# A change to a kernel

A Trainium2 kernel in raw Bass. Each change is traced through the code before it is run; then its result is given, and at the end why.

## The inputs

From the reference program:

~~~python
kernel_name = 'mk_flamingo_gated_d4_seqx_r8_2ff7d9'
~~~

The reference program's inputs, by name, type and shape:

~~~text
x: float32 [4, 512, 128]
ctx_1024: float32 [4, 154, 128]
mask_BxSxS2_bf0: bool [4, 512, 154]
g_xattn: float32 [4]
g_ffn: float32 [4]
L0_xattn_ln1_g: float32 [128]
L0_xattn_ln1_b: float32 [128]
L0_xattn_ln2_g: float32 [128]
L0_xattn_ln2_b: float32 [128]
L0_xattn_Wq: float32 [128, 1024]
L0_xattn_Wkv: float32 [128, 2048]
L0_xattn_Wo: float32 [1024, 128]
L0_ffn_gate_w: float32 [8, 128]
L0_ffn_gate_b: float32 [8]
L0_ffn_expert_bias: float32 [8]
L0_ffn_w1: float32 [8, 128, 512]
L0_ffn_b1: float32 [8, 512]
L0_ffn_w2: float32 [8, 512, 128]
L0_ffn_b2: float32 [8, 128]
L1_xattn_Wq: float32 [128, 128]
L1_xattn_bq: float32 [128]
L1_xattn_Wk: float32 [128, 128]
L1_xattn_bk: float32 [128]
L1_xattn_Wv: float32 [128, 128]
L1_xattn_bv: float32 [128]
L1_ffn_in_proj_w: float32 [384, 128]
L1_ffn_in_proj_b: float32 [384]
L1_ffn_out_w: float32 [128, 128]
L1_ffn_out_b: float32 [128]
L1_ffn_ln1_g: float32 [128]
L1_ffn_ln1_b: float32 [128]
L1_ffn_router_w: float32 [8, 128]
L1_ffn_router_b: float32 [8]
L1_ffn_w1: float32 [8, 128, 128]
L1_ffn_b1: float32 [8, 128]
L1_ffn_w2: float32 [8, 128, 128]
L1_ffn_b2: float32 [8, 128]
L1_ffn_ln2_g: float32 [128]
L1_ffn_ln2_b: float32 [128]
L2_xattn_Wq: float32 [128, 128]
L2_xattn_bq: float32 [128]
L2_xattn_Wk: float32 [128, 128]
L2_xattn_bk: float32 [128]
L2_xattn_Wv: float32 [128, 128]
L2_xattn_bv: float32 [128]
L2_xattn_Wo: float32 [128, 128]
L2_xattn_bo: float32 [128]
L2_ffn_w1_w: float32 [512, 128]
L2_ffn_w1_s: float32 [512]
L2_ffn_w2_w: float32 [512, 128]
L2_ffn_w2_s: float32 [512]
L2_ffn_h1_w: float32 [512, 512]
L2_ffn_h1_s: float32 [512]
L2_ffn_h2_w: float32 [512, 512]
L2_ffn_h2_s: float32 [512]
L2_ffn_w3_w: float32 [128, 512]
L2_ffn_w3_s: float32 [128]
L3_xattn_qkv_w: float32 [384, 128]
L3_xattn_qkv_b: float32 [384]
L3_xattn_sa_out_w: float32 [128, 128]
L3_xattn_sa_out_b: float32 [128]
L3_xattn_in_proj_w: float32 [384, 128]
L3_xattn_in_proj_b: float32 [384]
L3_xattn_mha_out_w: float32 [128, 128]
L3_xattn_mha_out_b: float32 [128]
L3_xattn_lin1_w: float32 [512, 128]
L3_xattn_lin1_b: float32 [512]
L3_xattn_lin2_w: float32 [128, 512]
L3_xattn_lin2_b: float32 [128]
L3_xattn_ln1_g: float32 [128]
L3_xattn_ln1_b: float32 [128]
L3_xattn_ln2_g: float32 [128]
L3_xattn_ln2_b: float32 [128]
L3_xattn_ln3_g: float32 [128]
L3_xattn_ln3_b: float32 [128]
L3_ffn_sim_matrix: float32 [128, 16]
L3_ffn_gates: float32 [16]
L3_ffn_q_proj: float32 [16, 128, 64]
L3_ffn_k_proj: float32 [16, 128, 64]
L3_ffn_v_proj: float32 [16, 128, 64]
L3_ffn_o_proj: float32 [16, 64, 128]
~~~

## The kernel

This version passes the check below. Parts that the changes do not touch are left out, as marked.

~~~python
from contextlib import ExitStack
import numpy as np
import concourse.bass as bass
from concourse import mybir
ALU = mybir.AluOpType
ACT = mybir.ActivationFunctionType
F32 = mybir.dt.float32
BF16 = mybir.dt.bfloat16
U8 = mybir.dt.uint8
I32 = mybir.dt.int32
U16 = mybir.dt.uint16
AX_X = mybir.AxisListType.X
P = 128
BATCH, SEQ, CTX = 4, 512, 154
TOKENS = BATCH * SEQ
TILES = TOKENS // P
QT = SEQ // P
# ... lines 18 to 26 left out
PAIRS = H0 // 2
# ... lines 28 to 43 left out
WEIGHTS = [
    {
# ... lines 46 to 48 left out
        "wo": (1024, lambda i: _kt(i["L0_xattn_Wo"])),
# ... lines 50 to 69 left out
    {
        "wq": (P, lambda i: i["L2_xattn_Wq"].T), "wk": (P, lambda i: i["L2_xattn_Wk"].T),
        "wv": (P, lambda i: i["L2_xattn_Wv"].T), "wo": (P, lambda i: i["L2_xattn_Wo"].T),
# ... lines 73 to 106 left out
    at, out = 0, {}
# ... lines 108 to 141 left out
    for part in range(3):
# ... lines 143 to 149 left out
SUBS = BATCH * PAIRS * 2 * QT
UNITS = SUBS // 4
GROUPS0 = BATCH * PAIRS
ONCE = {"similarity": "router_steps", "router_gate": "router_steps", "square": "router_steps", "squares": "router_steps",
        "bq_scaled": "filled", "bv_wide": "filled", "clear_shift": "filled", "context_rest": "filled", "ones": "filled",
        "clear": "filled", "tokens": "filled", "four_times": "filled", "wo_low": "filled", "mixed_low": "low_b", "summed": "router_steps", "ranked": "routed",
        "places": "placed", "tile_stats": "ve", "gathered": "low_b", "padded": "router_steps", "relative": "router_steps", "delta": "router_steps",
        "mix": "router_steps", "gates": "gate_steps", "gate_exp": "gate_steps"}
# ... lines 158 to 175 left out
class Kernel:
# ... lines 177 to 198 left out
    def mark(self, name, *key, n=1):
        of = self.family(name)
        self.count[of] = self.count.get(of, 0) + n
        self.times[name] = self.times.get(name, 0) + n
        key = key or (self.times[name],)
        assert self.counting != ((name, *key) in self.value_of), (name, key)
        self.value_of[(name, *key)] = self.count[of]
        return self.s[of]
    def at(self, name, *key):
        return self.s[self.family(name)], 1 if self.counting else self.value_of[(name, *key)]
# ... lines 209 to 211 left out
    def bank(self, pe, k, *event, n=1):
        old = {}
        for i in range(k, k + n):
            if i in self.freed:
                old[self.freed[i]] = True
            self.freed[i] = event
        for name, *key in old:
            pe.wait_ge(*self.at(name, *key))
        return self.psum[:, k * BANK:(k + n) * BANK]
    def bank_of(self, k, width=BANK):
        return self.psum[:, k * BANK:k * BANK + width]
# ... lines 223 to 243 left out
    def memory(self, const_widths, const_b_widths):
        nc, d = self.nc, self.dram
        self.psum = self.ctx.enter_context(nc.psum_tensor("banks", [P, 8 * BANK], F32))
# ... lines 247 to 255 left out
        self.gates = self.sb("gates", [P, 8])
# ... lines 257 to 274 left out
        for k, (slot, base) in enumerate([("a", 0), ("b", 0), ("c", 0), ("c", 386), ("c", 386 + 2576),
# ... lines 276 to 278 left out
            self.w.append({name: self.slots[slot][:, base + a:base + a + m] for name, (a, m) in at.items()})
            self.weight_plan.append((self.slots[slot][:, base:base + n], d[f"weights{k}"]))
# ... lines 281 to 289 left out
    def x_done(self, stage, b):
        return [("x0", QT * b + QT), ("x1", b), ("x2", b), ("x3", b), ("x4", 2 * b + 1), ("x5", b),
# ... lines 292 to 298 left out
        d, mark = self.dram, self.mark
# ... lines 300 to 315 left out
    def moments(self, ve, key, src, room, n=QT, r=P):
# ... lines 317 to 344 left out
    def scale(self, ve, key, src, dst, room, n=QT, r=P, gain=None, bias=None):
# ... lines 346 to 365 left out
    def turn(self, pe, key, src, bank, norm=None, rows=P):
# ... lines 367 to 372 left out
    def turned(self, ac, key, dst, bank, width=SEQ, scale=None, shift=None):
# ... lines 374 to 378 left out
    def follow_turn(self, pe, stage, b, bank=7):
        self.turn(pe, ("follow", stage, b), self.xn[:, self.rows_of(b), :], bank, ("follow", stage, b))
    def follow_turned(self, ac, stage, b, bank=7):
# ... lines 382 to 384 left out
    def products(self, pe, out, left, right, start, stop):
        for n, (a, b) in enumerate(((0, 0), (0, 1), (1, 0))):
            m = pe.matmul(out, left(a), right(b), start=start and n == 0, stop=stop and n == 2)
        return m
    def add_to_x(self, ve, t, psum, gate, row, factor=None, op=ALU.add):
        x, g, room = self.x[:, t, :], self.gates[:, gate:gate + 1], self.scratch[:, t % 4, :]
# ... lines 391 to 399 left out
        ve.wait_ge(*self.own("ve", ve.tensor_reduce(top, values, AX_X, ALU.max)))
        ve.wait_ge(*self.own("ve", ve.tensor_tensor(hot, values, top.unsqueeze(2).to_broadcast(wide), ALU.is_equal)))
        ve.wait_ge(*self.own("ve", ve.tensor_tensor(key, hot, places, ALU.mult)))
        ve.wait_ge(*self.own("ve", ve.tensor_reduce(best, key, AX_X, ALU.max)))
# ... lines 404 to 419 left out
    def image_memory(self):
# ... lines 421 to 431 left out
        self.inverse = [self.place(4) for _ in range(2)]
        self.spread = [self.place(2, 2, D0) for _ in range(2)]
        self.neg_max = [self.place(1) for _ in range(4)]
        self.mixed = self.place(PAIRS, SEQ)
        self.probs_parts = [t.rearrange("p h t n -> p (h t n)").bitcast(BF16).rearrange("p (h t n s) -> p h t n s", h=2, t=KT0 - 1, s=2)
                            for t in self.probs_t]
        self.weights_low = self.later[:, 0:1536].bitcast(BF16)
        self.x_parts = [self.later[:, a:a + SEQ].bitcast(BF16).rearrange("p (s n) -> p s n", s=2) for a in (1536, 1536 + SEQ)]
        wide = (BATCH - 1) * CTX + 2 * P
        self.ctxn_parts = self.later[:, 1536 + 2 * SEQ:1536 + 2 * SEQ + wide].bitcast(BF16).rearrange("p (s n) -> p s n", s=2)
        self.slot = [self.psum[:, 0:2 * BANK], self.psum[:, 2 * BANK:4 * BANK]]
        self.bank_a, self.bank_b = self.psum[:, 4 * BANK:5 * BANK], self.psum[:, 5 * BANK:6 * BANK]
        self.out_bank, self.side = self.psum[:, 6 * BANK:7 * BANK], self.psum[:, 7 * BANK:8 * BANK]
    def image_chores(self, i):
        out = []
        norm = lambda at, names: {**{at + t: (names[0], t) for t in range(QT)}, at + 4: (names[1], 0), at + 5: (names[2], 0),
                                  **{at + 6 + 2 * t: (names[3], t) for t in range(QT)}}
        for b in range(1, BATCH):
            steps = {**norm(0, ("once", "once_close", "once_power", "once_scale")), **norm(14, ("again", "again_close", "again_power", "again_scale")),
                     28: ("columns", 0), 29: ("x_low", 0)}
            first = (5, 37, 8 * PAIRS + 37)[b - 1]
            if i - first in steps:
                out.append((steps[i - first][0], b, steps[i - first][1]))
        for b in range(BATCH - 1):
            steps = {**norm(0, ("measure", "measure_close", "measure_power", "scale")), 14: ("follow", 0)}
            first = 8 * PAIRS * (b + 1) + 13
            if i - first in steps:
                out.append((steps[i - first][0], b, steps[i - first][1]))
        route = i - 8 * PAIRS * (BATCH - 1) - 30
        if route in (0, 3):
            out.append((("logits", None, None, "ranks")[route], 0, 0))
        elif route in range(5, 5 + 2 * ROUTED, 2):
            out.append(("send", (route - 5) // 2, 0))
# ... lines 465 to 473 stand in the diff
        return i // 4, i // 8, i // 8 // PAIRS, i // 8 % PAIRS, i % 4 // 2, i % 2
    def image_back(self, i):
        back, part = i // 4 - 2, i % 4
        return (back, part) if 0 <= back < UNITS and part in (0, 2) else (None, 0)
    def image_parts(self, n):
        w, p = self.w[0], n % PAIRS
        high = lambda name, at: w[name][:, at:at + P].bitcast(BF16).rearrange("p (n s) -> p n s", s=2)[:, :, 1]
        low = lambda at: self.weights_low[:, at:at + P]
        return ((high("wq", p * P), low(p * P)), (high("wkv", p * P), low(1024 + p * P)),
                (high("wkv", 1024 + p * P), low(2048 + p * P)), self.x_parts[n // PAIRS % 2])
    def in_room(self, b, k):
        return self.once_room[:, 2 * b + k, :]
    def image_pe(self, pe):
        w = self.w[0]
        pe.wait_ge(*self.at("dma_const", 16))
        self.turn(pe, ("in", 0), self.xn[:, 0:QT, :], 0, ("in", 0, 1))
        pe.wait_ge(*self.at("normed", "ctx", 0))
        self.turn(pe, ("ctxn", 0), self.ctxn[:, 0:QT, :], 1)
        self.turn(pe, ("ctxn", 1), self.ctxn[:, QT:QT + 1, :], 2, ("ctx", 1), CTX_LAST)
        self.turn(pe, ("ctx", 0), self.ctx_rows[:, 0:QT, :], 3)
        self.turn(pe, ("ctx", 1), self.ctx_rows[:, QT:QT + 1, :], 6, None, CTX_LAST)
        pe.wait_ge(*self.at("dma_weights0", 16))
        for part in range(4):
            self.image_project_pe(pe, 0, part)
        for i in self.image_steps():
            for what, b, _ in self.image_chores(i):
                if what == "columns":
                    self.turn(pe, ("in", b), self.xn[:, self.rows_of(b), :], 5, ("in", b, 1))
                elif what == "follow":
                    self.follow_turn(pe, 0, b, 5)
                elif what == "logits":
# ... lines 505 to 519 stand in the diff
            if back is not None:
                self.image_weigh_pe(pe, back, ((0, 1, 2), None, (3, 4))[part])
                if part == 2:
                    pe.wait_ge(*self.at("spread", back + 1))
                    for j in (0, 1):
# ... lines 525 to 530 stand in the diff
                self.image_project_pe(pe, i // 8 + 1, i % 8 // 2)
    def image_project_pe(self, pe, n, part):
        side, b = self.side, n // PAIRS
        queries, keys, values, x = self.image_parts(n)
        if part == 0:
            pe.wait_ge(*self.at("x_low0", b))
            pe.wait_ge(*self.at("weight_low", n % PAIRS // 4, 0))
            self.bank(pe, 7, "q_low", n + 1)
            m = self.products(pe, side, lambda s: queries[s], lambda s: x[:, s, :], True, True)
        elif part == 1:
            pe.wait_ge(*self.at("weight_low", n % PAIRS // 4, 1))
            self.bank(pe, 7, "k_low", 2 * n + 1)
            m = self.products(pe, side, lambda s: keys[s], lambda s: x[:, s, :], True, True)
        elif part == 2:
            self.bank(pe, 7, "v_low", 4 * n + 3)
            if n == 0:
                pe.wait_ge(*self.at("ctxn_low", 1))
                pe.wait_ge(*self.at("padded", 1))
            pe.wait_ge(*self.at("weight_low", n % PAIRS // 4, 2))
            c, c0 = self.ctxn_parts, b * CTX
            self.products(pe, side[:, 0:CTX], lambda s: keys[s], lambda s: c[:, s, c0:c0 + CTX], True, True)
            self.products(pe, side[:, 2 * P:3 * P], lambda s: c[:, s, c0:c0 + P], lambda s: values[s], True, True)
            if n % PAIRS == 0:
                pe.wait_ge(*self.at("four_times", b))
            for h in (0, 1):
                cols = slice(64 * h, 64 * h + 64)
                m = self.products(pe, side[:, 3 * P:4 * P][:, cols], lambda s: self.ctx_last[:, s, 32 * h:32 * h + P], lambda s: values[s][:, cols], True, True)
        else:
            self.bank(pe, 7, "v_low", 4 * n + 4)
            for t in range(QT):
                m = self.products(pe, side[:, t * P:(t + 1) * P], lambda s: x[:, s, t * P:(t + 1) * P], lambda s: values[s], True, True)
        m.then_inc(self.mark("projected"))
    def in_place(self, n, h):
        return self.at(f"dma_head{n % 2}{h}", 48 * (n // 2 + 1))
    def image_scores_pe(self, pe, i):
# ... lines 566 to 574 left out
        m.then_inc(self.mark("scores"))
# ... lines 576 to 591 left out
    def image_weigh_pe(self, pe, u, tiles):
        n = u // 2
        if tiles[0] == 0:
            pe.wait_ge(*self.at("low_a", 4 * u + 3))
            pe.wait_ge(*self.at("v_low", 4 * n + 4))
            self.bank(pe, 6, "mixed", u + 1)
# ... lines 598 to 600 left out
        orders = ((0, 1), (1, 1), (0, 0))
        for t in tiles:
            for which, (of_values, of_probs) in enumerate(orders):
                for h in (0, 1):
                    pe.matmul(self.out_bank[64 * h:64 * h + 64, 0:2 * P], self.v[n % 3][:, t, of_values, 64 * h:64 * h + 64],
                              self.probs_parts[u % 2][:, h, t, :, of_probs], start=t == 0 and which == 0, stop=False, skip_group_check=True)
        if tiles[-1] == KT0 - 2:
            rest = self.halves(self.rest_t[u % 2])
            for of_values, of_probs in orders:
                for j in (0, 1):
                    m = pe.matmul(self.out_bank[:, j * P:(j + 1) * P], self.v[n % 3][:, KT0 - 1 + j, of_values, :], rest[:, :, of_probs],
                                  start=False, stop=(of_values, of_probs) == orders[-1], skip_group_check=True)
            m.then_inc(self.mark("weighed"))
    def image_ve(self, ve):
        x, xn = self.x, self.xn
        for v in self.v:
            ve.memset(v[:, KT0 - 2:, :, :], 0.0)
        ve.memset(self.ctxn_parts[:, :, CTX_ROWS:], 0.0).then_inc(self.mark("padded"))
        ve.wait_ge(*self.at("dma_x0", 16))
        self.moments(ve, ("in", 0, 0), x[:, 0:QT, :], self.in_room(0, 0))
        self.scale(ve, ("in", 0, 0), x[:, 0:QT, :], xn[:, 0:QT, :], self.in_room(0, 0))
        ve.wait_ge(*self.at("normed", "in", 0, 0))
        self.moments(ve, ("in", 0, 1), xn[:, 0:QT, :], self.in_room(0, 1))
        self.scale(ve, ("in", 0, 1), xn[:, 0:QT, :], xn[:, 0:QT, :], self.in_room(0, 1))
        ve.wait_ge(*self.at("dma_ctx", 32))
        a, z = slice(0, QT), slice(QT, QT + 1)
        self.moments(ve, ("ctx", 0), self.ctx_rows[:, a, :], self.ctx_room[0])
        self.scale(ve, ("ctx", 0), self.ctx_rows[:, a, :], self.ctxn[:, a, :], self.ctx_room[0])
        self.moments(ve, ("ctx", 1), self.ctx_rows[:, z, :], self.ctx_room[1][:, 0:ROOM], 1, CTX_LAST)
        self.scale(ve, ("ctx", 1), self.ctx_rows[:, z, :], self.ctxn[:, z, :], self.ctx_room[1][:, 0:ROOM], 1, CTX_LAST)
        for part in range(4):
            self.image_lows_ve(ve, 0, part)
        for i in self.image_steps():
            for what, _, _ in self.image_chores(i):
                if what == "logits":
# ... lines 636 to 648 stand in the diff
                ve.wait_ge(*self.at("spread_kept", back + 1))
                ve.tensor_tensor(out, self.out_bank[:, 0:2 * P], out, ALU.mult).then_inc(self.mark("mixed"))
            if i < SUBS:
# ... lines 652 to 657 stand in the diff
            if 0 <= back < UNITS and i % 4 == 2:
                ve.wait_ge(*self.at("exp", 4 * back + 4))
                if back >= 2:
                    ve.wait_ge(*self.at("spread", back - 1))
                ve.reciprocal(self.inverse[back % 2], self.sums[back % 4]).then_inc(self.mark("inverted"))
            if 2 <= i < SUBS + 2:
                u, _, _, _, h, j = self.image_sub(i - 2)
                if u >= 2:
                    ve.wait_ge(*self.at("weighed", u - 1))
                ve.wait_ge(*self.at("turned_b", i - 1))
                ve.tensor_copy(self.probs_t[u % 2][:, h, 4, j * P:(j + 1) * P], self.bank_b[:, 0:P]).then_inc(self.mark("kept_b", i - 2))
            u = self.rest_due(i)
            if u is not None:
                whole = self.rest_t[u % 2]
                if u >= 2:
                    ve.wait_ge(*self.at("weighed", u - 1))
                ve.wait_ge(*self.at("turned_b", 4 * u + 6 if u < UNITS - 1 else SUBS + 1))
                ve.wait_ge(*self.own("ve", ve.tensor_copy(whole, self.bank_b[:, P:2 * P])))
                ve.tensor_tensor(self.halves(whole)[:, :, 0], self.bank_b[:, P:2 * P], self.halves(whole)[:, :, 1],
                                 ALU.subtract).then_inc(self.mark("low_c", u))
            for what, b, t in self.image_chores(i):
                rows = self.rows_of(b)
                if what == "once":
                    ve.wait_ge(*self.at(f"dma_x{b}", 16))
                    self.stats_of(ve, x[:, rows, :], self.in_room(b, 0), t)
                elif what == "once_close":
                    self.close_moments(ve, ("in", b, 0), self.in_room(b, 0))
                elif what == "once_scale":
                    self.scale_tile(ve, ("in", b, 0), x[:, rows, :], xn[:, rows, :], self.in_room(b, 0), t)
                elif what == "again":
                    ve.wait_ge(*self.at("normed", "in", b, 0))
                    self.stats_of(ve, xn[:, rows, :], self.in_room(b, 1), t)
                elif what == "again_close":
# ... lines 691 to 725 left out
    def image_ac(self, ac):
# ... lines 727 to 736 left out
        for part in range(4):
            self.image_keep_ac(ac, 0, part)
        for i in self.image_steps():
# ... lines 740 to 762 left out
            if back is not None and part == 2:
                out = self.mixed[:, back // 2 % PAIRS, back % 2 * 2 * P:(back % 2 + 1) * 2 * P]
                b = back // 2 // PAIRS
                if b >= 1:
                    ac.wait_ge(*self.at("brought", QT * (b - 1) + 2 * (back % 2) + 2))
                ac.wait_ge(*self.at("spread_turned", back + 1))
                ac.activation(out, self.out_bank[:, 2 * P:4 * P], ACT.Copy).then_inc(self.mark("spread_kept"))
            if i == 4:
                ac.wait_ge(*self.at("dma_rows", 16))
                ac.activation(self.gates[:, :], self.rows[:, 0:8], ACT.Tanh).then_inc(self.mark("gates"))
            if i // 8 + 1 < GROUPS0 and i % 8 in (0, 2, 4, 6):
                self.image_keep_ac(ac, i // 8 + 1, i % 8 // 2)
    def image_columns_ac(self, ac, b, bank):
        w = self.w[0]
        if b >= 2:
            ac.wait_ge(*self.at("projected", 4 * PAIRS * (b - 1)))
# ... lines 779 to 781 left out
    def image_keep_ac(self, ac, n, part):
        side = self.side
        ac.wait_ge(*self.at("projected", 4 * n + part + 1))
        if part == 0:
            if n >= 2:
                ac.wait_ge(*self.at("scores", 8 * n - 8))
            ac.activation(self.q[n % 2][:, 0, :], side, ACT.Copy, scale=D0 ** -0.5).then_inc(self.mark("q_high"))
        elif part in (1, 2):
# ... lines 790 to 802 left out
    def image_po(self, po):
# ... lines 804 to 834 left out
        for i in self.image_steps():
# ... lines 836 to 842 left out
            if i in (16, 24):
                whole = w["wo"][:, (i // 8 - 2) * BANK:(i // 8 - 1) * BANK]
                po.tensor_tensor(self.halves(whole)[:, :, 0], whole, self.halves(whole)[:, :, 1], ALU.subtract).then_inc(self.mark("wo_low"))
            back = i // 4 - 3
            if 0 <= back < UNITS and i % 4 == 0:
                whole = self.mixed[:, back // 2 % PAIRS, back % 2 * 2 * P:(back % 2 + 1) * 2 * P]
                po.wait_ge(*self.at("mixed", back + 1))
                po.tensor_tensor(self.halves(whole)[:, :, 0], whole, self.halves(whole)[:, :, 1], ALU.subtract).then_inc(self.mark("mixed_low"))
            if (i + 10) % (8 * PAIRS) == 0 and (i + 10) // (8 * PAIRS) < BATCH:
                self.four_times_po(po, (i + 10) // (8 * PAIRS))
# ... lines 853 to 882 left out
    def four_times_po(self, po, b):
        if b:
            po.wait_ge(*self.at("projected", 4 * (PAIRS * b - 1) + 3))
# ... lines 886 to 949 left out
        bank = self.bank(pe, k, "hot1", part)
# ... lines 951 to 961 left out
        ve.wait_ge(*self.own("ve", ve.tensor_tensor(logits, src, row["L0_ffn_gate_b"].unsqueeze(1).to_broadcast(wide), ALU.add)))
        ve.wait_ge(*self.own("ve", ve.tensor_tensor(logits, logits, row["L0_ffn_expert_bias"].unsqueeze(1).to_broadcast(wide), ALU.add)))
# ... lines 964 to 971 left out
        n, hot, before, ones = tiles.stop - tiles.start, self.hot1, self.cb["before"], self.cb["ones"]
# ... lines 973 to 975 left out
        bank = self.bank(pe, k, "placed1", part)
# ... lines 977 to 994 left out
        ve.wait_ge(*self.own("ve", ve.tensor_tensor(room, src, self.c["region"].unsqueeze(1).to_broadcast(wide), ALU.add)))
        ve.wait_ge(*self.own("ve", ve.tensor_tensor(room, room, self.hot1[:, tiles, :], ALU.mult)))
        ve.wait_ge(*self.own("ve", ve.tensor_reduce(self.number1[:, 0:n], room, AX_X, ALU.add)))
# ... lines 998 to 1035 left out
    def halves(self, words):
        return words.bitcast(BF16).rearrange("p (n s) -> p n s", s=2)
# ... lines 1038 to 1042 left out
    def experts_pe(self, pe):
# ... lines 1044 to 1053 left out
        def up(s):
            pe.wait_ge(*self.at("columns1_low", s))
            x = self.halves(self.columns1[s % 2])
            for f in range(FT):
                if f % 2 == 0:
                    bank = self.bank(pe, 2 + 2 * (s % 2) + f // 2, "relu1", s, f + 1)
                self.products(pe, bank[:, f % 2 * SORT:(f % 2 + 1) * SORT], lambda part: weights("w1", s, f, part),
                              lambda part: x[:, :, 1 - part], True, True).then_inc(self.mark("up1", s, f))
        def down(s):
            bank = self.bank(pe, 6, "shifted1", s)
            for f in range(FT):
                if f % 2 == 0:
                    pe.wait_ge(*self.at("relu1_low", s, f // 2))
                h = self.halves(self.hidden1[s % 2][:, f, :])
                m = self.products(pe, bank[:, 0:SORT], lambda part: weights("w2", s, f, part), lambda part: h[:, :, 1 - part], f == 0, f == FT - 1)
# ... lines 1069 to 1119 left out
    def experts_ve(self, ve):
# ... lines 1121 to 1126 left out
        for s in range(SORTED + 3):
            if s < SORTED:
                ve.wait_ge(*self.at("columns1", s))
                x = self.halves(self.columns1[s % 2])
                ve.tensor_tensor(x[:, :, 0], self.columns1[s % 2], x[:, :, 1], ALU.subtract).then_inc(self.mark("columns1_low", s))
            if 0 <= s - 1 < SORTED:
                o = s - 1
                for g in (0, 1):
                    ve.wait_ge(*self.at("relu1", o, 2 * g + 1))
                    whole = self.hidden1[o % 2][:, 2 * g:2 * g + 2, :].rearrange("p f n -> p (f n)")
                    h = self.halves(whole)
# ... lines 1138 to 1144 left out
        for b in range(BATCH):
            ve.wait_ge(*self.at(f"dma_x{b}", 32))
            rows = self.rows_of(b)
            ve.scalar_tensor_tensor(self.x[:, rows, :], self.added1[:, rows, :], self.gates[:, 4:5], self.x[:, rows, :], ALU.mult,
# ... lines 1149 to 1191 left out
    def onehead_pe(self, pe):
        w = self.w[2]
        parts = ((0, P), (1, CTX_REST))
        def weigh(b):
# ... lines 1196 to 1231 left out
        for b in range(BATCH):
# ... lines 1233 to 1241 left out
            if b > 0:
                weigh(b - 1)
            if b > 1:
                self.follow_turn(pe, 2, b - 2)
        weigh(BATCH - 1)
# ... lines 1247 to 1317 left out
    def onehead_po(self, po):
        self.follow_power(po, 1, BATCH - 1)
        po.wait_ge(*self.at("dma_weights7", 16))
        for name in ("qk", "v"):
            for c in range(self.w[7][name].shape[1] // BANK):
                whole = self.w[7][name][:, c * BANK:(c + 1) * BANK]
                po.tensor_tensor(self.halves(whole)[:, :, 0], whole, self.halves(whole)[:, :, 1], ALU.subtract).then_inc(self.mark("low7"))
# ... lines 1325 to 1342 left out
    def batch_loop(self):
        for k in range(BATCH * EXPERTS + 2):
            b, x = (k - 2) // EXPERTS, (k - 2) % EXPERTS
            closing = ({0: "measure", 1: "scale", 2: "measure_x", 3: "scale_x", 5: "turn"}.get(x), b - 1) if b > 0 else (None, 0)
            yield k if k < BATCH * EXPERTS else None, k - 2 if k >= 2 else None, closing
    def batch_pe(self, pe):
# ... lines 1349 to 1358 left out
        for b in range(BATCH):
            pe.wait_ge(*self.at("mixed3", b))
            self.turn(pe, ("mixed", b), self.mixed3[:, self.rows_of(b), :], b)
        for b in range(BATCH):
            pe.wait_ge(*self.at("columns", "mixed", b))
# ... lines 1364 to 1367 left out
        for b in range(BATCH):
            self.turn(pe, ("heads", b), y[:, self.rows_of(b), :], b, ("heads", b))
# ... lines 1370 to 1381 left out
        for up, down, (what, b) in self.batch_loop():
# ... lines 1383 to 1395 left out
            if what == "turn":
                self.follow_turn(pe, 3, b)
    def batch_ac(self, ac):
# ... lines 1399 to 1403 left out
        for b in range(BATCH):
            self.turned(ac, ("mixed", b), self.xt[:, self.cols_of(b)], b)
# ... lines 1406 to 1412 left out
        for up, down, (what, b) in self.batch_loop():
# ... lines 1414 to 1420 left out
            if what == "turn":
# ... lines 1422 to 1453 left out
        part = lambda n: qkv[:, :, n * P:(n + 1) * P]
# ... lines 1455 to 1466 left out
        ve.wait_ge(*self.own("ve", ve.tensor_reduce(most, by_key, AX_X, ALU.max)))
        ve.tensor_tensor(score, score, over(most), ALU.subtract).then_inc(self.mark("relative3"))
        ve.wait_ge(*self.at("exp3", 0))
        ve.wait_ge(*self.own("ve", ve.tensor_reduce(total, by_key, AX_X, ALU.add)))
        ve.wait_ge(*self.own("ve", ve.reciprocal(total, total)))
        ve.wait_ge(*self.own("ve", ve.tensor_tensor(score, score, over(total), ALU.mult)))
# ... lines 1473 to 1498 left out
        ve.wait_ge(*self.own("ve", ve.tensor_reduce(self.top3, probs, AX_X, ALU.max)))
        ve.tensor_tensor(probs, probs, per_token(self.top3), ALU.subtract).then_inc(self.mark("centred3"))
        ve.wait_ge(*self.at("exp3", 1))
        ve.wait_ge(*self.own("ve", ve.tensor_reduce(self.mass3, probs, AX_X, ALU.add)))
        ve.wait_ge(*self.own("ve", ve.reciprocal(self.mass3, self.mass3)))
        ve.wait_ge(*self.own("ve", ve.tensor_tensor(probs, probs, per_token(self.mass3), ALU.mult)))
        i = self.one_hot_of_max(ve, probs, self.c["down8"], self.top3, self.key3a, hot, key1)
        ve.wait_ge(*self.own("ve", i))
        ve.wait_ge(*self.own("ve", ve.scalar_tensor_tensor(probs, hot, -4.0, probs, ALU.mult, ALU.add)))
        i = self.one_hot_of_max(ve, probs, self.c["down8"], self.top3, self.key3b, self.hot3b, key2)
        ve.wait_ge(*self.own("ve", i))
        ve.wait_ge(*self.own("ve", ve.tensor_tensor(key1, key1, key2, ALU.min)))
# ... lines 1511 to 1517 left out
        for up, down, (what, b) in self.batch_loop():
# ... lines 1519 to 1528 left out
        for what in ("measure", "scale"):
# ... lines 1530 to 1533 left out
    def batch_close_ve(self, ve, what, b):
# ... lines 1535 to 1539 left out
        elif what == "scale":
# ... lines 1541 to 1543 left out
            ve.scalar_tensor_tensor(x, rows, self.gates[:, 5:6], x, ALU.mult, ALU.add).then_inc(self.mark("x3", b))
# ... lines 1545 to 1553 left out
        for up, down, (what, b) in self.batch_loop():
# ... lines 1555 to 1560 left out
    def context_memory(self, heads):
# ... lines 1562 to 1570 left out
        a.halves = [self.place(2, SEQ, dt=BF16) for _ in range(2)]
# ... lines 1572 to 1576 left out
        a.inverse, a.mixed = [self.place(HALF) for _ in range(2)], [self.place(HALF) for _ in range(2)]
# ... lines 1578 to 1584 left out
        if heads == 16:
            a.wq, a.wk, a.wv, a.wo = w["wq"], w["wk"], w["wv"], w["wo"]
            a.out_row = self.row["L2_xattn_bo"]
        else:
            a.wq, a.wk, a.wv = (w["in"][:, n * P:(n + 1) * P] for n in range(3))
            a.wo, a.out_row = w["mha_out"], self.row["L3_xattn_mha_out_b"]
# ... lines 1591 to 1593 left out
    def context_items(self, a):
        out, n = [], 2 * a.steps
        for u in range(2 * BATCH):
            b, h = u // 2, u % 2
            out += [(u + (i + 0.5) / n, "score", u, 2 * h + i // a.steps, i % a.steps) for i in range(n)]
            out.append((u + 0.999, "negate", u, 0, 0))
            if h == 0:
                out.append((u + 0.72, "values", b, 0, 0))
            elif b + 1 < BATCH:
                out.append((u + 0.12, "query", b + 1, 0, 0))
                out += [(u + 0.6 + 0.1 * g, "rows", b + 1, g, 7) for g in range(GROUPS)]
            out.append((u + 1.28, "lift", u, 0, 0))
            terms = []
            for c in range(a.chunks):
                terms += [("term", u, c, g) for g in range(GROUPS)]
                if c:
                    terms.append(("weigh", u, c - 1, 0))
            terms.append(("weigh", u, a.chunks - 1, 0))
            out += [(u + 1.38 + 0.88 * i / len(terms), *item) for i, item in enumerate(terms)]
            out += [(u + 2.27 + 0.1 * j, "divide", u, j, 0) for j in range(2)]
            out.append((u + 2.56, "finish", u, 0, 0))
        if a.stage == 4:
            out += [(1.2, "measure", 3, BATCH - 1, 0), (1.6, "scale", 3, BATCH - 1, 0), (2.2, "turn", 3, BATCH - 1, 0)]
            for b in range(BATCH - 1):
                out += [(2 * b + 3 + at, what, 4, b, 0) for at, what in ((0.65, "measure"), (0.88, "scale"), (1.1, "turn"))]
# ... lines 1619 to 1628 left out
    def context_spread(self, pe, out, halves, g, order):
        for r, part in enumerate(order):
            rows = out[WIDE * r:WIDE * (r + 1), :]
            if part is None:
                m = pe.matmul(rows, self.cb["eye_b"][0:WIDE, 2 * WIDE:3 * WIDE], halves[0:WIDE, 0, :], start=True, stop=True)
            else:
                m = pe.matmul(rows, self.cb["eye_b"][:, WIDE * g:WIDE * (g + 1)], halves[:, part, :], start=True, stop=True)
        return m
    def context_pe(self, pe, a, brought):
# ... lines 1638 to 1642 left out
        def rows(b, g, k):
            bank = self.bank(pe, k, "query_rows", s, b, g)
            pe.wait_ge(*self.at("query_low", s, b))
            self.context_spread(pe, bank, a.halves[b % 2], g, (0, 0, None, 1)).then_inc(self.mark("query_spread", s, b, g))
# ... lines 1647 to 1660 left out
        bank = self.bank(pe, 7, "out_bias", s)
        pe.wait_ge(*self.at("bv_wide", s))
        pe.matmul(bank[:, 0:P], a.bv_wide, a.wo, start=True, stop=True).then_inc(self.mark("bv_out", s))
        for what, u, c, g in self.context_items(a):
# ... lines 1665 to 1709 left out
            elif what == "weigh":
# ... lines 1711 to 1721 left out
            elif what == "finish":
                bank = self.bank(pe, 7, *brought(u))
                for j in (0, 1):
                    pe.wait_ge(*self.at("divided", s, u, j))
                    m = pe.matmul(bank[:, j * P:(j + 1) * P], a.mixed[u % 2][:, j * P:(j + 1) * P], a.wo, start=True, stop=True)
                m.then_inc(self.mark("brought", s, u))
            elif what == "turn":
                self.follow_turn(pe, u, c)
    def context_ac(self, ac, a):
        s = a.stage
        def query(b):
# ... lines 1733 to 1737 left out
            ac.activation(a.halves[b % 2][:, 0, :], self.bank_of(7), ACT.Identity, bias=a.bq_scaled,
# ... lines 1739 to 1754 left out
        for what, u, c, g in self.context_items(a):
# ... lines 1756 to 1771 left out
            elif what == "turn":
                self.follow_turned(ac, u, c)
    def context_ve(self, ve, a, finish):
# ... lines 1775 to 1786 left out
        for what, u, c, g in self.context_items(a):
# ... lines 1788 to 1806 left out
                ve.wait_ge(*self.own("ve", ve.tensor_copy(out[:, :, 0, :], most)))
                ve.tensor_tensor(out[:, :, 1, :], most, out[:, :, 0, :], ALU.subtract).then_inc(self.mark("shift", s, u))
            elif what == "divide":
                at = slice(c * P, (c + 1) * P)
                ve.wait_ge(*self.at("weighed", s, u, a.chunks - 1))
                if u >= 2:
                    ve.wait_ge(*self.at("brought", s, u - 2))
                ve.wait_ge(*self.own("ve", ve.reciprocal(a.inverse[u % 2][:, at], self.bank_of(5)[:, HALF + c * P:HALF + (c + 1) * P])))
                ve.tensor_tensor(a.mixed[u % 2][:, at], self.bank_of(5)[:, at], a.inverse[u % 2][:, at], ALU.mult).then_inc(self.mark("divided", s, u, c))
            elif what == "finish":
                ve.wait_ge(*self.at("brought", s, u))
# ... lines 1818 to 1837 left out
    def query_low(self, po, a, b):
        po.wait_ge(*self.at("query_high", a.stage, b))
        po.tensor_tensor(a.halves[b % 2][:, 1, :], a.exact[b % 2], a.halves[b % 2][:, 0, :],
# ... lines 1841 to 1871 left out
    def mask(self, b):
        halves = self.xn_words[:, 0:TILES * P].rearrange("p (b n) -> p b n", b=BATCH).bitcast(BF16)
        wide = QT * CTX
        return (halves[:, b, 0:wide].rearrange("p (t k) -> p t k", t=QT),
                halves[:, b, wide:wide + wide // 2].bitcast(U8).rearrange("p (t k) -> p t k", t=QT))
# ... lines 1877 to 1906 left out
    def masked_ve(self, ve):
        self.barrier(ve, 4)
        ve.wait_ge(*self.at("dma_weights4", 16))
        def finish(u):
# ... lines 1911 to 1917 left out
            ve.scalar_tensor_tensor(x, room, self.gates[:, 2:3], x, ALU.mult, ALU.add).then_inc(self.mark("x4", u))
# ... lines 1919 to 1940 left out
    def scaled_pe(self, pe):
# ... lines 1942 to 1944 left out
        for b in range(BATCH):
            pe.wait_ge(*self.at("xt_low5", b))
            for f in range(FT):
# ... lines 1948 to 1950 left out
                for side, name, event in ((0, "w1", "silu5"), (1, "w2", "gate5")):
                    bank = self.bank(pe, 2 * (n % 3) + side, event, n)
                    m = self.products(pe, bank, lambda part: w[name][:, 0, part, f * P:(f + 1) * P],
                                      lambda part: self.xt5[:, part, self.cols_of(b)], True, True)
                m.then_inc(self.mark("up5", n))
        bank = self.bank(pe, 7, "square5", 1)
# ... lines 1957 to 1960 left out
        for step, layer, b in self.scaled_layers():
            if layer < 2:
                src = self.gated5[:, b] if layer == 0 else self.hidden5[0][b % 2]
                pe.wait_ge(*(self.at("gate_low5", FT * b + FT - 1) if layer == 0 else self.at("hidden5", 0, b, FT - 1)))
                for o in range(FT):
                    bank = self.bank(pe, n % 4, "gelu5", layer, b, o)
                    n += 1
                    for i in range(FT):
                        m = self.products(pe, bank, lambda part: w[("h1", "h2")[layer]][:, i, part, o * P:(o + 1) * P],
                                          lambda part: src[:, part, i, :], i == 0, i == FT - 1)
                    m.then_inc(self.mark("layer5", layer, b, o))
            else:
# ... lines 1973 to 1975 left out
                for j in range(QT):
                    for i in range(FT):
                        m = self.products(pe, bank[:, j * P:(j + 1) * P], lambda part: h[:, part, i, j * P:(j + 1) * P],
# ... lines 1979 to 2013 left out
        ve.wait_ge(*self.own("ve", ve.tensor_copy(out[:, 0, :], src)))
# ... lines 2015 to 2040 left out
        ve.wait_ge(*self.own("ve", ve.tensor_scalar(self.square5, self.square5, 1e-12, None, ALU.max)))
# ... lines 2042 to 2044 left out
        ve.wait_ge(*self.own("ve", ve.tensor_scalar(self.gate, self.gate, 1.0, None, ALU.add)))
# ... lines 2046 to 2054 left out
                    ve.wait_ge(*self.own("ve", ve.tensor_copy(h[:, 0, o, :], self.whole5[n % 2])))
# ... lines 2056 to 2082 left out
    def decoder_pe(self, pe):
# ... lines 2084 to 2094 left out
        for b in range(BATCH):
            self.turn(pe, ("values", b), self.values6[:, self.rows_of(b), :], b)
# ... lines 2097 to 2103 left out
        for b in range(BATCH):
            self.turn(pe, ("first", b), y[:, self.rows_of(b), :], b, ("first", b))
        self.context_pe(pe, self.decoder, lambda u: ("taken6", u))
        for b in range(BATCH):
            self.turn(pe, ("second", b), y[:, self.rows_of(b), :], b, ("second", b))
# ... lines 2109 to 2134 left out
        for what in ("values", "first"):
# ... lines 2136 to 2152 left out
    def decoder_norm_ve(self, ve, which, b, gain=None):
# ... lines 2154 to 2158 left out
    def decoder_ve(self, ve):
# ... lines 2160 to 2175 left out
        ve.wait_ge(*self.own("ve", ve.tensor_tensor(delta, delta, score, ALU.mult)))
# ... lines 2177 to 2183 left out
            ve.wait_ge(*self.own("ve", ve.tensor_tensor(rows, rows, row["L3_xattn_sa_out_b"].unsqueeze(1).to_broadcast([P, QT, P]), ALU.add)))
# ... lines 2185 to 2200 left out
        for b in range(BATCH):
# ... lines 2202 to 2211 left out
            ve.wait_ge(*self.own("ve", ve.tensor_tensor(rows, rows, row["L3_xattn_lin2_b"].unsqueeze(1).to_broadcast([P, QT, P]), ALU.add)))
# ... lines 2213 to 2215 left out
            ve.scalar_tensor_tensor(x, rows, self.gates[:, 3:4], x, ALU.mult, ALU.add).then_inc(self.mark("x6", b))
# ... lines 2217 to 2221 left out
        room = lambda b: self.room[:, 2 * BATCH + b, :]
        self.follow_power(po, 5, BATCH - 1)
        for b in range(BATCH):
            self.power(po, ("first", b), room(b))
        po.wait_ge(*self.at("deviation", "first", BATCH - 1))
        self.context_po(po, self.decoder)
        for b in range(BATCH):
            self.power(po, ("second", b), room(b))
        for b in range(BATCH):
            if b == 0:
                po.memset(self.parts7[0:96, :], 0.0).then_inc(self.mark("clear7"))
            elif b == 2:
                self.router_root_po(po, 0)
            self.power(po, ("close", 6, b), room(b))
            if b < BATCH - 1:
                self.follow_power(po, 6, b)
    def mixture_memory(self):
        self.work_at = 0
        self.length7, self.junk7 = self.place(TILES), [self.place(P) for _ in range(2)]
        self.logits7, self.active7, self.rest7 = (self.place(TILES, E3) for _ in range(3))
        self.idle7, self.top7, self.best7, self.total7 = (self.place(TILES) for _ in range(4))
        self.key7, self.hot7a, self.hot7b = (self.place(TILES, E3) for _ in range(3))
        self.mix7_t = self.place(TOKENS)
        self.parts7 = self.place(TOKENS, dt=BF16)
        self.rest7_t = self.place(TOKENS)
        self.second7 = self.place(TOKENS, dt=BF16)
        self.scaled7 = [self.place(SEQ) for _ in range(6)]
        self.q7, self.k7 = ([self.place(SEQ) for _ in range(2)] for _ in range(2))
        self.half7, self.v7 = self.place(SEQ), [self.place(QT, P) for _ in range(2)]
        self.probs7, self.probs7_t = [self.place(SEQ) for _ in range(2)], [self.place(QT, P) for _ in range(2)]
        self.attended7 = [self.place(SEQ) for _ in range(2)]
        self.mixed7 = [self.place(SEQ) for _ in range(3)]
        self.col7 = [self.place(3) for _ in range(4)]
# ... lines 2255 to 2262 stand in the diff
        waiting = []
        for b in range(BATCH + 1):
            if b < BATCH:
                for x in range(E3):
                    yield b, x, waiting.pop(0) if waiting else []
            for now in waiting:
                yield b, None, now
            if b < BATCH:
                yield b, E3, []
                waiting = pieces(b)
    def mixture_bank(self, *event):
        self.small_at[event] = len(self.small_at) % 4
        return self.small_at[event]
    def mixture_pe(self, pe):
        w = self.w[7]
        spread1 = self.cb["spread1"].rearrange("p (e m) -> p e m", e=E3)
        spread2 = self.cb["spread2"].rearrange("p (e m) -> p e m", e=E3 // 2)
        self.barrier(pe, 7)
        pe.wait_ge(*self.at("low7", 6))
        def weights_of(selector, b, *event):
            bank = self.bank(pe, self.mixture_bank(*event), *event)
            return pe.matmul(bank, selector, self.parts7[0:96, self.cols_of(b)], start=True, stop=True)
        def products(b, x):
            both = (x, x + 1)
            words = {e: self.halves(self.scaled7[(E3 * b + e) % 6]) for e in both}
            if x == 0:
                self.bank(pe, 4, "projected7_k", b)
                self.bank(pe, 5, "projected7_v", b)
            for e in both:
                pe.wait_ge(*self.at("scaled7_low", E3 * b + e))
                of = self.halves(w["qk"][:, e * P:(e + 1) * P])
                self.products(pe, self.bank_of(4), lambda part: of[:, :, 1 - part], lambda part: words[e][:, :, 1 - part], e == 0, e == E3 - 1)
            for n, (of, at) in enumerate(((1, 1), (1, 0), (0, 1))):
                for e in both:
                    o = slice(64 * (e % 2), 64 * (e % 2) + 64)
                    m = pe.matmul(self.bank_of(5)[o, :], self.halves(w["v"][:, e * D3:(e + 1) * D3])[:, :, of], words[e][:, :, at],
                                  start=e < 2 and n == 0, stop=e >= E3 - 2 and n == 2)
            m.then_inc(self.mark("products7", E3 // 2 * b + x // 2))
        for b, x, pieces in self.mixture_steps():
            if x is not None and x < E3:
# ... lines 2303 to 2305 left out
                if x >= 3 and x % 2:
                    products(b, x - 3)
            elif x == E3:
                products(b, E3 - 2)
# ... lines 2310 to 2320 left out
            for what, o, t in pieces:
                q, k, n = self.q7[o % 2], self.k7[o % 2], (t + 1) * P
                tile = QT * o + t
                if what == "scores":
# ... lines 2325 to 2329 left out
                elif what == "turn":
# ... lines 2331 to 2335 left out
                elif what == "weigh":
# ... lines 2337 to 2360 left out
        bank = self.bank(pe, k, "logits7", b)
# ... lines 2362 to 2368 left out
        bank = self.bank(pe, k, "small_columns", 7, b)
# ... lines 2370 to 2390 left out
    def mixture_ac(self, ac):
        y = self.xn
        self.barrier(ac, 7)
        for b, x, pieces in self.mixture_steps():
# ... lines 2395 to 2411 left out
            for what, o, t in pieces:
                tile, n = QT * o + t, (t + 1) * P
                if what == "scores":
# ... lines 2415 to 2420 left out
                elif what == "turn":
# ... lines 2422 to 2426 left out
                elif what == "weigh" and t == QT - 1:
# ... lines 2428 to 2489 left out
    def mixture_ve(self, ve):
        self.barrier(ve, 7)
        for b, x, pieces in self.mixture_steps():
            for what, o, t in pieces:
                if what == "turn":
# ... lines 2495 to 2520 left out
            for what, o, t in pieces:
                tile, n = QT * o + t, (t + 1) * P
                c = self.col7[tile % 4]
                if what == "scores":
                    ve.wait_ge(*self.at("scores7", tile))
                    ve.wait_ge(*self.own("ve", ve.tensor_reduce(c[:, 0:1], self.bank_of(self.small_at["exp7", tile], n), AX_X, ALU.max, negate=True)))
# ... lines 2527 to 2535 left out
                elif what == "bring" and t == E3 // 2 - 1:
                    ve.wait_ge(*self.at("brought7", E3 // 2 * o + t))
                    for j in range(QT):
                        x = self.x[:, QT * o + j, :]
                        i = ve.scalar_tensor_tensor(x, self.bank_of(7)[:, j * P:(j + 1) * P], self.gates[:, 7:8], x, ALU.mult, ALU.add)
                    i.then_inc(self.mark("x7", o))
    def mixture_po(self, po):
        self.barrier(po, 7)
        for n in range(BATCH * E3):
# ... lines 2545 to 2550 left out
            po.tensor_tensor(self.halves(z)[:, :, 0], z, self.halves(z)[:, :, 1], ALU.subtract).then_inc(self.mark("scaled7_low", n))
# ... lines 2552 to 2646 left out
~~~

## The check

Each version is built for the chip and then run in the instruction-level simulator with its race detector on. The run must end, and the outputs must be finite and agree with the reference within bounds. A version can fail by a data race, a semaphore race, a deadlock, NaN or inf, wrong values, a read of memory that it has not written, or a refusal by the build. The simulator fills memory that was never written with NaN and refuses most reads of bytes that still belong to an earlier tile.

## Change 1, to the kernel above

~~~diff
--- before.py
+++ after.py
@@ -465,9 +465,7 @@
         return out
     def image_late(self, i):
         b, late = i // (8 * PAIRS) - 1, i % (8 * PAIRS)
-        return (b, (6, 7, 10, 11).index(late)) if b >= 0 and late in (6, 7, 10, 11) else None
-    def late_bank(self, b, t):
-        return 5 if b < BATCH - 1 else (7, 4)[t % 2]
+        return (b, (6, 10).index(late) * 2) if b >= 0 and late in (6, 10) else None
     def image_steps(self):
         return range(SUBS + 15)
     def image_sub(self, i):
@@ -505,15 +503,6 @@
                     self.route_logits_pe(pe, 0, 5)
                 elif what == "ranks":
                     self.route_ranks_pe(pe, 0, 5)
-            if self.image_late(i):
-                b, t = self.image_late(i)
-                pe.wait_ge(*self.at("mixed_low", 2 * PAIRS * (b + 1) - int(t < 2)))
-                pe.wait_ge(*self.at("wo_low", 2))
-                bank = self.bank(pe, self.late_bank(b, t), "x0", QT * b + t + 1)
-                for p in range(PAIRS):
-                    of, by = self.halves(self.mixed[:, p, t * P:(t + 1) * P]), self.halves(w["wo"][:, p * P:(p + 1) * P])
-                    m = self.products(pe, bank[:, 0:P], lambda part: of[:, :, 1 - part], lambda part: by[:, :, 1 - part], p == 0, p == PAIRS - 1)
-                m.then_inc(self.mark("brought"))
             if i < SUBS:
                 self.image_scores_pe(pe, i)
             back, part = self.image_back(i)
@@ -525,6 +514,17 @@
                         t = pe.transpose(self.out_bank[:, (2 + j) * P:(3 + j) * P],
                                          self.spread[back % 2][:, j, :, :].rearrange("p h d -> p (h d)"), self.eye)
                     t.then_inc(self.mark("spread_turned"))
+            if self.image_late(i):
+                b, t = self.image_late(i)
+                pe.wait_ge(*self.at("mixed_low", 2 * PAIRS * (b + 1) - int(t < 2)))
+                pe.wait_ge(*self.at("wo_low", 2))
+                bank = self.bank(pe, 5, "x0", QT * b + t + 2)
+                for j in (t, t + 1):
+                    for p in range(PAIRS):
+                        of, by = self.halves(self.mixed[:, p, j * P:(j + 1) * P]), self.halves(w["wo"][:, p * P:(p + 1) * P])
+                        m = self.products(pe, bank[:, (j - t) * P:(j - t + 1) * P], lambda part: of[:, :, 1 - part], lambda part: by[:, :, 1 - part],
+                                          p == 0, p == PAIRS - 1)
+                    m.then_inc(self.mark("brought"))
             if 2 <= i < SUBS + 2 or self.rest_due(i) is not None:
                 self.image_turn_pe(pe, i - 2)
             if i // 8 + 1 < GROUPS0 and i % 8 in (0, 2, 4, 6):
@@ -636,13 +636,6 @@
                     self.route_hot_ve(ve, 0, 5)
                 elif what == "ranks":
                     self.route_places_ve(ve, 0, 5)
-            if self.image_late(i):
-                b, t = self.image_late(i)
-                if (b, t) == (0, 0):
-                    ve.wait_ge(*self.at("gates", 1))
-                ve.wait_ge(*self.at("brought", QT * b + t + 1))
-                tile = self.x[:, QT * b + t, :]
-                ve.scalar_tensor_tensor(tile, self.bank_of(self.late_bank(b, t), P), self.gates[:, 0:1], tile, ALU.mult, ALU.add).then_inc(self.mark("x0"))
             back = i // 4 - 2
             if 0 <= back < UNITS and i % 4 == 3:
                 out = self.mixed[:, back // 2 % PAIRS, back % 2 * 2 * P:(back % 2 + 1) * 2 * P]
@@ -652,6 +645,14 @@
                 u = i // 4
                 ve.wait_ge(*self.at("scores", i + 1))
                 ve.tensor_reduce(self.neg_max[i % 4], self.slot[i % 2][:, 0:KEYS0], AX_X, ALU.max, negate=True).then_inc(self.mark("max"))
+            if self.image_late(i):
+                b, t = self.image_late(i)
+                if (b, t) == (0, 0):
+                    ve.wait_ge(*self.at("gates", 1))
+                for j in (t, t + 1):
+                    ve.wait_ge(*self.at("brought", QT * b + j + 1))
+                    tile = self.x[:, QT * b + j, :]
+                    ve.scalar_tensor_tensor(tile, self.bank_b[:, (j - t) * P:(j - t + 1) * P], self.gates[:, 0:1], tile, ALU.mult, ALU.add).then_inc(self.mark("x0"))
             if i >= 1 and (i - 1) // 8 + 1 < GROUPS0 and (i - 1) % 8 in (0, 2, 4, 6):
                 self.image_lows_ve(ve, (i - 1) // 8 + 1, (i - 1) % 8 // 2)
             back = i // 4 - 1
@@ -2255,8 +2256,8 @@
     def mixture_steps(self):
         def pieces(b):
             out = []
-            for i in range(QT + 2):
-                out.append([(what, b, t) for what, t in (("turn", i - 1), ("scores", i), ("weigh", i - 2)) if 0 <= t < QT])
+            for i in range(QT + 3):
+                out.append([(what, b, t) for what, t in (("turn", i - 2), ("scores", i), ("weigh", i - 3)) if 0 <= t < QT])
             for p in range(E3 // 2 + 1):
                 out.append([(what, b, n) for what, n in (("scale", p), ("bring", p - 1)) if 0 <= n < E3 // 2])
             return out
~~~

### Trace

1. Hunks in order.
 a. `image_late` returns b and t in (0, 2) at `late` 6 and 10 instead of four tiles at 6, 7, 10, 11; `late_bank` is gone.
 b. PE: the old late block before `image_scores_pe` is removed.
 c. PE: a new late block stands after `image_weigh_pe` and before `image_turn_pe`. It puts two tiles into columns 0:P and P:2P of bank 5 and increments `brought` after each.
 d. VE: the old late block is removed.
 e. VE: a new block after the `max` reduce reads `bank_b` twice and marks `x0` twice.
 f. `mixture_steps`: `turn` is at i-2, `weigh` at i-3, over QT + 3 rounds. This touches `probs7`, `probs7_t`, `col7` and the small banks.

2. Constants. "wo" is 1024 wide with one P block per pair, so PAIRS = 8, 8 * PAIRS = 64, SUBS = 256 and `image_steps` runs over 0..270. The late steps are 70 and 74 for b = 0, 134 and 138 for b = 1, and 262 and 266 for b = 3. All are inside the range. `index(late) * 2` gives t = 0 or 2. `late_bank` had two users, both removed.

3. Are the mixed rows ready? At i = 70, t = 0 and both j use columns 0:256, the half written by even units. The wait is `mixed_low` 2*8*1 - 1 = 15. PO marks number back + 1 = 15 at back = 14, i = 68, after VE's `mixed` 15 at i = 67. At i = 74 the wait is 16, marked by PO at i = 72 after `mixed` at i = 71. For b = 3 the waits are 63 and 64, marked at PO steps 260 and 264 and used at 262 and 266. Closed by `int(t < 2)`, which still fits both tiles of a pair.

4. Is `mixed` overwritten too early, or does AC wait for ever? For back = 16 AC runs at i = 74 and waits for `brought` 4*0 + 0 + 2 = 2, which PE gives at step 70. For back = 17, i = 78, it waits for 4, given at step 74. PE step 74 now runs the weighing of unit 16 before its late block. The printed weighing waits there ask for `spread` 17, whose `inverted` VE marks at step 70. Nothing printed there waits for `x0` of step 74. AC's `spread_kept` waits only for `brought` 2 and PE's transposes. No cycle.

5. Semaphore counts. `mark("brought")` is called once per j in PE order, so tile 4b + j is count 4b + j + 1, and VE waits for exactly that. `x0` is also marked once per tile, and the bank event is `"x0", QT * b + t + 2`, the second tile's mark: for b = 0, t = 0 that is 2, and for b = 3, t = 2 it is 16. The last total stays 16, which `x_done` asks for with `("x0", QT * b + QT)`. Closed.

6. Bank 5 hand-over. PE's late block at i = 70 calls `self.bank(pe, 5, ...)`, so it waits for the last registered event on bank 5. The previous user is the turn of step 69, whose `kept_b` comes in VE step 69. VE step 70 then runs `max` (needs `scores` 71, issued earlier in PE step 70), late, and `kept_b` for sub 68. PE's turn of sub 68 comes after late and VE's copy after `x0`, so the orders agree. The code of `image_turn_pe` is left out; its registration on bank 5 was already needed for b < 3. `columns` (steps 33, 65, 129), `follow` (91, 155, 219) and the routing chores (222, 225) do not meet a late step. No deadlock is seen.

7. The last batch. It used banks 7 and 4 and now uses 5. At 262 the attention turns are over (`i < SUBS + 2` = 258); the last rest waits for `turned_b` SUBS + 1 = 257. `self.bank` carries the order into the following stage through `freed`. Banks 7 and 4 keep their earlier events, so later users wait for those.

8. PSUM written bits. Tile t+1 starts with `p == 0` as start, which clears the bits of the whole bank. Tile t's accumulation has ended with `p == PAIRS - 1`, and its data stay, since only bits are cleared. The groups follow one another rather than interleave. Values close.

9. Can PE and VE be in bank 5 at once? PE increments `brought` 1, then issues 24 matmuls into `bank[:, P:2P]`. VE waits only for `brought` 1 before reading `bank_b[:, 0:P]`. Nothing orders that read after tile t+1. The bytes are disjoint, but bank and quadrants are the same. "PSUM — Partial Sum Buffer" in the Trainium skill says such a pair raises a collision on the chip even on disjoint columns. Whether the race detector works by bytes or by bank decides this. The passing code gives a hint: `up` in `experts_pe` puts two f into one bank, `bank[:, f % 2 * SORT:...]`, and marks `up1` after each f. If the left-out `relu1` waits for each f alone, ScalarE reads one half while PE writes the other. That reader is left out, so this is a hint and not a proof. The suspicion stays open.

10. VE neighbours. `scalar_tensor_tensor` has one PSUM input, one SBUF tensor and a [P, 1] scalar, as before; the two tiles are disjoint in `x`. The `gates` wait comes first at (0, 0), and AC marks it at i = 4. Measuring of b = 0 starts at step 77, later than 74. The moved block feeds nothing between its old and new place: `mixed` runs at i % 4 == 3, late at i % 4 == 2.

11. Mixture rounds. `low7` counts 6 = E3/4 + E3/8, so E3 = 16 (D3 = 64). There are QT + 3 = 7 attention lists and 9 scale/bring lists, 16 in all, against 15 before. `for x in range(E3)` pops exactly 16, so nothing spills. `weigh` 3 is in round 6 and `scale` 0 in round 7, still one apart.

12. Buffers in the mixture. In round i the order is turn(i-2), scores(i), weigh(i-3). If `probs7` alternates by tile, exp(i) overwrites what turn(i-2) reads; PE issues that turn before scores(i) in the same round, so a wait of exp on that turn can be met. The wait itself is in left-out lines. For `probs7_t` the distance between turn and weigh is still one. `col7` has four by `tile % 4`, and scores leads turn by two. `q7`, `k7`, `v7` alternate by batch and are last read in round 6 at the latest, before batch o + 2 is projected.

13. Small banks. `mixture_bank` numbers events in PE's order, and consumers look up `small_at`, so a changed sequence keeps names and banks together. Each bank is released by its event through `self.bank`. A printed consumer such as the VE scores reduce runs in the same round as its producer, so no printed line makes a cycle.

14. Weighing. Counts, data order and values close. The riskiest new access is the read of `bank_b[:, 0:P]` while PE fills P:2P: `brought` QT * b + j + 1 covers its bytes, but nothing covers the bank. Next comes the unseen wait guarding `probs7`. On byte-level checking the version ends correctly; on bank-level checking it would fail as a bank conflict at i = 70. The per-f `up1` marks tilt towards byte-level checking, so a pass is somewhat more likely.

Verdict before the run: it passes the check (chance of passing: 62 in 100).

### Result

The version failed with a data race.

~~~text
PsumBankConflict: PSUM bank conflict (core 0): DVE READ(banks) and the earlier PE WRITE(banks) both use PSUM bank 5, partitions 0-31, and nothing orders them: the earlier instruction is PE instruction #1604 and engine DVE is only synchronized with PE instructions through #1582.
Prior Instruction I-2154 :  PE Matmult out=[dt.float32@banks_set+2688:[[4096, 128], [1, 128]]] in=[dt.bfloat16@weights_a_set+7945:[[8232, 128], [2, 128]], dt.bfloat16@work_set+42761:[[43600, 128], [2, 128]]] start_tensor_calc=False stop_tensor_calc=False tile_size=(128, 128) tile_position=(0, 0) 
Current Instruction I-16171 : DVE TensorScalarPtr wait:S[brought]>=1 out=[dt.float32@x_set:[[2048, 128], [1, 128]]] in=[dt.float32@banks_set+2560:[[4096, 128], [1, 128]], dt.float32@gates_set:[[8, 128], [1, 1]], dt.float32@x_set:[[2048, 128], [1, 128]]] op0=AluOpType.mult reverse0=False op1=AluOpType.add reverse1=False apply_transpose=False is_tensor_scalar_addr=False is_scalar_tensor_tensor=True is_tensor_tensor_scan=False negate_second_output=False  update:S[x]++1
~~~

## Trying a fix

Step 9 found it: DVE's `x0` read from banks+2560, released by `brought` >= 1, meets PE #1604 writing the second tile at banks+2688 in bank 5. DVE is synchronized only through PE #1582. Both reads must follow the pair's second `brought`.

~~~diff
--- before.py
+++ after.py
@@ -650,6 +650,6 @@
                 if (b, t) == (0, 0):
                     ve.wait_ge(*self.at("gates", 1))
+                ve.wait_ge(*self.at("brought", QT * b + t + 2))
                 for j in (t, t + 1):
-                    ve.wait_ge(*self.at("brought", QT * b + j + 1))
                     tile = self.x[:, QT * b + j, :]
                     ve.scalar_tensor_tensor(tile, self.bank_b[:, (j - t) * P:(j - t + 1) * P], self.gates[:, 0:1], tile, ALU.mult, ALU.add).then_inc(self.mark("x0"))
~~~

PE issues the pair without needing VE between the tiles, so `brought` QT * b + t + 2 is reachable and covers every late write to bank 5. The next bank user waits for the pair's second `x0`; both counts stay unchanged. The main risk is a second fault in the mixture: `turn` now trails `scores` by two rounds, and the waits that guard `probs7` are left out. Steps 11 to 13 make a pass more likely. Chance of passing: 77 in 100.

The patched version passed the check.

The run confirms that one wait for the pair's second `brought` cures the race; the patched version was not run on a chip. It gives up VE's read of the first tile during PE's work on the second, an overlap that the bank does not allow. "Both reads must follow the pair's second `brought`" is too strict: a wait on PE for the first tile's `x0` before the second tile's matmuls would order the two as well. "The next bank user waits for the pair's second `x0`" rests for the turn on the left-out `image_turn_pe`. The changed mixture rounds passed only together with the rest.

## Why change 1 failed

The deciding rule is the message's own: two engines' accesses to one PSUM bank and the same partitions need an order, even where the columns are disjoint. Before the change, each late filling held one tile, with VE's read after its only `brought`, and the next `self.bank` call on that bank waited for its `x0`. On a chip an overlap would do harm: the Trainium skill's "PSUM — Partial Sum Buffer" page reports `PSUM_COLLISION` and mostly wrong read data.

The trace in hindsight. Step 9 found the exact pair, the bank and the page that calls it a collision, then left the suspicion open; step 14 named the step i = 70. Both allowed that the detector might compare bytes. For that they leaned on the `up1` marks in `experts_pe`, whose ScalarE reader is not printed. A mark after each f does not show that a reader waits on each f alone.

The printed code points the other way. The removed VE code read one tile per bank filling, and `self.bank(pe, self.late_bank(b, t), "x0", QT * b + t + 1)` made the next `self.bank` call on that bank wait until the read was done. `image_project_pe` puts several groups into bank 7 but increments `projected` only once, after the last of them.

Step 14 then ranked an uncovered bank below a guess about the checker. Its other worry, the unseen wait guarding `probs7`, brought no fault in the patched version.

To carry over. When a change puts two output tiles into one PSUM bank with one semaphore mark per tile, check that every read by another engine is ordered against every matmul into that bank and its quadrants, even where the columns are disjoint: either the read waits for the last of them, or the matmuls after the tile it reads wait for the read.
